# A change to a kernel

A Trainium2 kernel in raw Bass. Each change is traced through the code before it is run; then its result is given, and at the end why.

## The inputs

The reference program's inputs, by name, type and shape:

~~~text
x: float32 [32, 256, 256]
ctx_1024: float32 [32, 120, 256]
L0_attn_input_weights: float32 [256, 256]
L0_attn_xis: float32 [256]
L0_attn_proj_matrix: float32 [256, 256]
L0_xattn_Wq: float32 [256, 256]
L0_xattn_bq: float32 [256]
L0_xattn_Wk: float32 [256, 256]
L0_xattn_bk: float32 [256]
L0_xattn_Wv: float32 [256, 256]
L0_xattn_bv: float32 [256]
L0_xattn_Wo: float32 [256, 256]
L0_xattn_bo: float32 [256]
L0_ffn_cn_w1: float32 [256, 256]
L0_ffn_cn_b1: float32 [256]
L0_ffn_cn_w2: float32 [256, 128]
L0_ffn_cn_b2: float32 [128]
L0_ffn_cn_w3: float32 [128, 64]
L0_ffn_cn_b3: float32 [64]
L0_ffn_cn_w4: float32 [64, 1]
L0_ffn_cn_b4: float32 [1]
L0_ffn_gc_w1: float32 [256, 128]
L0_ffn_gc_b1: float32 [128]
L0_ffn_gc_w2: float32 [128, 64]
L0_ffn_gc_b2: float32 [64]
L0_ffn_gc_w3: float32 [64, 1]
L0_ffn_gc_b3: float32 [1]
L0_ffn_adaptive_range: float32 [1]
L1_attn_W_in: float32 [1024, 256]
L1_attn_conv_w: float32 [512, 1, 4]
L1_attn_conv_b: float32 [512]
L1_attn_A_log: float32 [512, 16]
L1_attn_D: float32 [512]
L1_attn_W_out: float32 [256, 512]
L1_ffn_router_w: float32 [256, 8]
L1_ffn_router_b: float32 [8]
L1_ffn_expert_w: float32 [8, 256, 256]
L1_ffn_expert_b: float32 [8, 256]
~~~

## The kernel

This version passes the check below. Parts that the changes do not touch are left out, as marked.

~~~python
from contextlib import ExitStack
import numpy as np
import concourse.bass as bass
from concourse import mybir
F32 = mybir.dt.float32
BF16 = mybir.dt.bfloat16
ALU = mybir.AluOpType
ACT = mybir.ActivationFunctionType
AX = mybir.AxisListType.X
P = 128
B, S, D = 32, 256, 256
KEYS = 120
HEADS, DK = 16, 16
NB = 2
G = B // NB
T = NB * S
NT = T // P
DC = D // P
HC = HEADS // DC
DV = DK + 1
INNER, STATES, TAPS = 512, 16, 4
IC = INNER // P
PAD = TAPS - 1
EXPERTS = 8
# ... lines 25 to 50 left out
for _name, _n in [("xis", DC), ("bq", DC), ("bk", DC), ("cn_b1", 2), ("cn_b2", 1), ("cn_b3", 1), ("cn_b4", 1),
# ... lines 52 to 63 left out
    "gc_w1": (P, DC * 128), "gc_w2": (P, 64), "gc_w3": (64, P),
    "winT": (P, DC * 2 * INNER), "woutT": (P, IC * D),
    "router_w": (P, DC * EXPERTS), "expert_w": (P, DC * EXPERTS * D), "expert_b": (EXPERTS, D),
    "columns": (P, N_COLUMNS), "rows": (P, N_ROWS), "ident": (P, P),
}
class Signal:
# ... lines 70 to 76 stand in the diff
    def start(self, eng, g):
        self.eng, self.g, self.n = eng, g, 0
    def then(self, ins):
        self.n += 1
        return ins.then_inc(self.sem, 1)
    def settle(self, behind=0):
        self.eng.wait_ge(self.sem, self.at(self.g, self.n - behind))
    def link(self, ins):
        self.then(ins)
        self.settle()
# ... lines 87 to 92 stand in the diff
        def sem(name, per=1, head=0):
            return Signal(ctx.enter_context(nc.semaphore(name)), per, head)
        def chain(name, per):
            return Chain(ctx.enter_context(nc.semaphore(name)), per)
        bank = [ctx.enter_context(nc.psum_tensor(f"bank{i}", [P, 512], F32)) for i in range(8)]
        W = {name: sb("w_" + name, list(shape)) for name, shape in WEIGHTS.items()}
        def col(name, k=0, rows=P):
            at = COLUMNS[name][0] + k
            return W["columns"][0:rows, at:at + 1]
# ... lines 102 to 117 left out
        half_b4 = sb("half_b4", [P, 1])
# ... lines 119 to 123 left out
        head_rows = sb("head_rows16", [2 * HEADS, HEADS, KEYS], BF16)
        ident16 = sb("ident16", [P, P], BF16)
        x0 = sb("x0", [P, NT, D])
        x0T = sb("x0T", [P, DC, T])
        ctxT = sb("ctxT", [P, DC, NB * KEYS])
# ... lines 129 to 134 left out
        vals = sb("vals", [KEYS, NB, HEADS, DV])
        qT = sb("qT", [P, DC, T])
        smax = sb("smax", [P, NT, HEADS])
        smax_hi = sb("smax_hi", [P, NT, 2, HEADS], BF16)
        smax_rest = sb("smax_rest", [P, NT, HEADS])
        smaxT = sb("smaxT", [2 * HEADS, T], BF16)
        probs = sb("probs", [KEYS, 4, 2, S])
        wsum = sb("wsum", [P, NT, HEADS])
        ctxn = feats[:, :, :].rearrange("p c (t h d) -> p (c t) h d", t=2, h=HEADS)
# ... lines 144 to 150 left out
        def in_spare(k, n, rows=P):
            return spare[0:rows, k * NB * S:(k + n) * NB * S]
        h1 = in_spare(0, 2).rearrange("p (b r s) -> p b r s", b=NB, r=2)
        h2 = in_spare(2, 1).rearrange("p (b s) -> p b s", b=NB)
        h3 = in_spare(3, 1, 64).rearrange("p (b s) -> p b s", b=NB)
        gate = in_spare(4, 1).rearrange("p (b s) -> p b s", b=NB)
        couple = in_spare(5, 1).rearrange("p (b s) -> p b s", b=NB)
        turn = sq[:, :, :].rearrange("p c (b s) -> p c b s", b=NB)
        xpad = sb("xpad", [P, IC, NB, PAD + S])
# ... lines 160 to 164 left out
        a_ring = sb("a_ring", [P, RING, NB, S])
        state = sb("state", [P, 3, T])
        ysum = sb("ysum", [P, 2, T])
        yT = xpad[:, :, :, PAD:PAD + S]
        ctxTb = sb("ctxTb", [P, DC, NB * KEYS])
        ctxb = sb("ctxb", [KEYS, NB, D])
# ... lines 171 to 184 left out
        class Norm:
            def __init__(self, name, x, xT):
# ... lines 187 to 191 left out
                self.xT = xT
# ... lines 193 to 198 left out
                if xT is not None:
# ... lines 200 to 204 left out
        n1, n2, n3 = Norm("ln1", x12, x12T), Norm("ln2", x12, x12T), Norm("ln3", x3, x3T)
        n4, n5, n6 = Norm("ln4", x45, x45T), Norm("ln5", x45, x45T), Norm("ln6", x6, None)
        x1b, acc = x12, x6
        loaded_w = sem("loaded_w")
        loaded_x = sem("loaded_x", 3 * 16)
        loaded_ctx = sem("loaded_ctx", 2 * 16)
        stored = sem("stored", 16, 1)
# ... lines 212 to 234 left out
        logits_ready = sem("logits_ready", NB * HEADS // 2)
        probs_ready = sem("probs_ready", NB * HEADS // 2)
        pv_ready = sem("pv_ready", NB * HEADS // 2)
# ... lines 238 to 246 left out
        CYC = 3 * NB
        l1_psum = sem("l1_psum", CYC)
        l1_ready = sem("l1_ready", 2 * CYC)
        l2_psum = sem("l2_psum", CYC)
        l2_ready = sem("l2_ready", CYC)
        l3_psum = sem("l3_psum", CYC)
        l3_ready = sem("l3_ready", CYC)
        l4_psum = sem("l4_psum", CYC)
        gate_ready = sem("gate_ready", CYC)
        cyc_chain = chain("cyc_chain", 3 * CYC)
        z_ready = sem("z_ready", 2 * CYC, 1)
# ... lines 258 to 265 left out
        delta_ready = sem("delta_ready", IC)
        STEPS = IC * STATES
        decay_ready = sem("decay_ready", STEPS)
        scanned = chain("scanned", len(PLAN))
# ... lines 270 to 281 left out
        MOE = NT * EXPERTS // 2
        expert_ready = sem("expert_ready", MOE)
        acc_start = sem("acc_start", 2)
        expert_added = sem("expert_added", 2 * MOE, 1)
# ... lines 286 to 301 left out
        def norm_rstd(a, n, g):
            a.wait_ge(n.var_ready.sem, n.var_ready.at(g, 1))
            a.activation(n.logv[:, :], n.mv[:, :, 1], ACT.Ln, bias=eps[:, :]).then_inc(n.log_ready.sem, 1)
            a.wait_ge(n.log_ready.sem, n.log_ready.at(g, 1))
            a.activation(n.rstd[:, :], n.logv[:, :], ACT.Exp, scale=-0.5).then_inc(n.rstd_ready.sem, 1)
# ... lines 307 to 311 left out
        def norm_turn(pe, n, g, banks):
            for c in range(DC):
                for t in range(NT):
                    pe.wait_ge(n.x_ready.sem, n.x_ready.at(g, t + 1))
                    last = pe.transpose(banks[c][:, t * P:(t + 1) * P], n.x[:, t, c * P:(c + 1) * P], ident[:, :])
                last.then_inc(n.turned.sem, 1)
        def norm_copy(a, n, g, banks):
            for c in range(DC):
                a.wait_ge(n.turned.sem, n.turned.at(g, c + 1))
                a.copy(n.xT[:, c, :], banks[c][:, :]).then_inc(n.xT_ready.sem, 1)
        def tiles(bank_, half=None):
            return bank_[:, :].rearrange("p (t d) -> p t d", t=2)
        OUT = [bank[2], bank[3]]
        TURN = [bank[4], bank[5]]
        MB = [bank[6], bank[7]]
        def added_after(s):
            return 4 * (s // 2) + 3 + s % 2
        block = ctx.enter_context(nc.Block())
        @block.sync
        def _(sp):
# ... lines 332 to 344 stand in the diff
                sp.wait_ge(v_psum.sem, v_psum.at(g, 1))
                sp.sem_inc(held.sem, 1)
                sp.wait_ge(kT_psum.sem, kT_psum.at(g, 1))
                sp.sem_inc(held.sem, 1)
            def back_free(g):
                sp.wait_ge(n5.sub_ready.sem, n5.sub_ready.at(g, 2))
                sp.sem_inc(held.sem, 1)
# ... lines 352 to 369 stand in the diff
            store(G - 1)
            sp.wait_ge(stored.sem, stored.at(G, 0))
        @block.tensor
        def _(pe):
            def mm(o, l, r, start, stop):
                return pe.matmul(o, l, r, start=start, stop=stop)
            def setup():
                pe.wait_ge(loaded_w.sem, 16 * (len(W) + 1))
                pe.wait_ge(const_v.sem, const_v.per)
                pe.wait_ge(const_p.sem, 3)
                for r in range(DC):
                    for c in range(DC):
                        mm(bank[r][:, 0:D], rf_scaled[:, c, r * P:(r + 1) * P], rfwT[:, c, :], c == 0, False)
                    mm(bank[r][:, 0:D], rf_norm[:, r * P:(r + 1) * P], rf_sqsum[:, :], False, True)\
                        .then_inc(const_t.sem, 1)
            def rfs(g):
                pe.wait_ge(loaded_x.sem, loaded_x.at(g, 48))
                pe.wait_ge(sqsum_ready.sem, sqsum_ready.at(g, 1))
                for r in range(DC):
                    for c in range(DC):
                        mm(bank[r][:, :], rf_scaled[:, c, r * P:(r + 1) * P], x0T[:, c, :], c == 0, False)
                    mm(bank[r][:, :], rf_norm[:, r * P:(r + 1) * P], sqsum[:, :], False, True)\
                        .then_inc(dots_ready.sem, 1)
            def project(g, n, ready, lhsT, rhs, k, banks, wait_each=None):
                if wait_each is None:
                    pe.wait_ge(ready.sem, ready.at(g, ready.per))
# ... lines 396 to 401 left out
            def key_values(g):
                pe.wait_ge(feats_ready.sem, feats_ready.at(g, DC))
                for e in range(DC):
                    for c in range(DC):
                        last = mm(bank[0][:, e * 240:(e + 1) * 240], wk[:, c, e * P:(e + 1) * P], ctxT[:, c, :],
                                  c == 0, c == DC - 1)
                last.then_inc(kT_psum.sem, 1)
                for b in range(NB):
                    for c in range(DC):
                        last = mm(bank[1][0:KEYS, b * D:(b + 1) * D], ctxT[:, c, b * KEYS:(b + 1) * KEYS],
                                  wv[:, c, :], c == 0, c == DC - 1)
                last.then_inc(v_psum.sem, 1)
            def queries(g):
                pe.wait_ge(n1.xT_ready.sem, n1.xT_ready.at(g, DC))
                pe.wait_ge(n1.sum_ready.sem, n1.sum_ready.at(g, 2))
                for e in range(DC):
                    for c in range(DC):
                        last = mm(bank[2 + e][:, :], wq[:, c, e * P:(e + 1) * P], n1.xT[:, c, :], c == 0, c == DC - 1)
                    last.then_inc(q_psum.sem, 1)
            def scores(g, s0, s1):
                pe.wait_ge(vals_ready.sem, vals_ready.at(g, NB))
                for s in range(s0, s1):
# ... lines 424 to 429 left out
                    for half in range(2):
                        last = mm(bank[2 * pair + half][:, 0:480], qT[:, e, t * P:(t + 1) * P],
                                  kmask[:, t // 2, e, 4 * half:4 * half + 4, :], True, True)
                    last.then_inc(scores_ready.sem, 1)
            def turn_maxima(g):
                pe.wait_ge(hi_ready.sem, hi_ready.at(g, 1))
                pe.wait_ge(n1.xT_ready.sem, n1.xT_ready.at(g, DC))
                smaxT_bank = bank[4][0:2 * HEADS, 0:T // 2].bitcast(BF16)
# ... lines 438 to 441 left out
            def weigh(g, s):
                b, pair = divmod(s, HEADS // 2)
# ... lines 444 to 447 left out
                for k in range(2):
                    h = 2 * pair + k
                    dst = bank[s % 4][0:KEYS, k * S:(k + 1) * S]
                    mm(dst, kmask[:, b, h // HC, h % HC, :], qT[:, h // HC, b * S:(b + 1) * S], True, False)
                    last = mm(dst, head_rows[:, h, :], smaxT[:, b * S:(b + 1) * S], False, True)
                last.then_inc(logits_ready.sem, 1)
            def mix(g, s):
                b, pair = divmod(s, HEADS // 2)
# ... lines 456 to 458 left out
                for q in range(2):
                    for k in range(2):
                        h = 2 * pair + k
                        last = mm(bank[4 + q][:, h * DV:(h + 1) * DV], probs[:, s % 4, k, q * P:(q + 1) * P],
                                  vals[:, b, h, :], True, True)
                last.then_inc(pv_ready.sem, 1)
            def attend(g, s0, s1):
                for s in range(s0, s1):
                    if s < NB * HEADS // 2:
                        weigh(g, s)
                    if s >= 2:
                        mix(g, s - 2)
            def output(g):
                pe.wait_ge(probs_ready.sem, probs_ready.at(g, NB * HEADS // 2))
                for c in range(DC):
                    for t in range(NT):
                        pe.wait_ge(ctxn_ready.sem, ctxn_ready.at(g, t + 1))
                        last = pe.transpose(bank[c][:, t * P:(t + 1) * P],
                                            ctxn[:, t, c * HC:(c + 1) * HC, :].rearrange("p h d -> p (h d)"),
                                            ident[:, :])
                    last.then_inc(ctxn_turned.sem, 1)
                project(g, n2, ctxnT_ready, ctxnT, wo, DC, OUT)
            def glob(g):
                z = bank[0]
                pe.wait_ge(zsum_ready.sem, zsum_ready.at(g, DC))
                for c in range(DC):
                    last = mm(z[:, 0:NB], gc_w1[:, c, :], zsum[:, c, :], c == 0, c == DC - 1)
                last.then_inc(glob_psum.sem, 1)
                pe.wait_ge(glob_ready.sem, glob_ready.at(g, 1))
# ... lines 488 to 499 stand in the diff
                        for c in range(DC):
# ... lines 501 to 521 stand in the diff
                for t in range(NT):
                    pe.wait_ge(z_ready.sem, z_ready.at(g, 2 * (CYC - NB) + 2 * (t // 2) + 2))
                    for c in range(DC):
                        last = pe.transpose(OUT[t // 2][:, t % 2 * D + c * P:t % 2 * D + (c + 1) * P],
                                            n2.xT[:, c, t * P:(t + 1) * P], ident[:, :])
                    if t % 2:
                        last.then_inc(n3.sub_ready.sem, 1)
            def mamba_in(g, b):
# ... lines 530 to 532 left out
                for j in range(2 * IC):
                    if j >= 2:
                        pe.wait_ge(in_read.sem, in_read.at(g, j - 1))
                    for c in range(DC):
                        last = mm(MB[j % 2][:, :], winT[:, c, j * P:(j + 1) * P], n3.xT[:, c, :], c == 0, c == DC - 1)
# ... lines 538 to 547 left out
            def gated_in(g):
                pe.wait_ge(n4.xT_ready.sem, n4.xT_ready.at(g, DC))
                pe.wait_ge(loaded_ctx.sem, loaded_ctx.at(g, 32))
                for b in range(NB):
                    for c in range(DC):
                        last = mm(MB[0][0:KEYS, b * S:(b + 1) * S], ctxTb[:, c, b * KEYS:(b + 1) * KEYS],
                                  n4.xT[:, c, b * S:(b + 1) * S], c == 0, c == DC - 1)
                last.then_inc(u_psum.sem, 1)
            def gated_out(g, m):
# ... lines 557 to 559 left out
                for t in range(NT):
                    last = mm(MB[t // 2][:, t % 2 * D:t % 2 * D + D], uu[:, t * P:(t + 1) * P],
                              ctxb[:, t // 2, :], True, True)
                    if t % 2:
                        last.then_inc(n5.sub_ready.sem, 1)
            def router(g):
                pe.wait_ge(n5.xT_ready.sem, n5.xT_ready.at(g, DC))
                for t in range(NT):
                    for c in range(DC):
                        last = mm(MB[0][:, t * EXPERTS:(t + 1) * EXPERTS], n5.xT[:, c, t * P:(t + 1) * P],
# ... lines 570 to 582 left out
            def experts(g, s0, s1):
                for s in range(s0, s1):
                    pair, t = s // NT, s % NT
                    if s >= 2:
                        pe.wait_ge(expert_added.sem, expert_added.at(g, added_after(s - 2)))
                    else:
                        pe.wait_ge(acc_start.sem, acc_start.at(g, 2))
                    for c in range(DC):
                        last = mm(MB[s % 2][:, :], n5.xT[:, c, t * P:(t + 1) * P],
                                  expert_w[:, c, pair * 2 * D:(pair + 1) * 2 * D], c == 0, c == DC - 1)
                    last.then_inc(expert_ready.sem, 1)
            def turn(f, m, b):
# ... lines 595 to 604 left out
                if b is not None:
                    norm_turn(pe, n5, b, MB)
                    router(b)
                if f is not None:
                    norm_turn(pe, n1, f, TURN)
                    queries(f)
                if b is not None:
                    expert_bias(b)
                for k in range(4):
                    if f is not None:
                        scores(f, 2 * k, 2 * k + 2)
                    if b is not None:
# ... lines 617 to 641 stand in the diff
                    mamba_out(m)
                    norm_turn(pe, n4, m, [bank[0], bank[1]])
                if f is not None:
                    norm_turn(pe, n3, f, TURN)
            setup()
            dots_ready.start_ahead(pe)
            pe.wait_ge(const_a.sem, 4)
# ... lines 649 to 655 stand in the diff
        def _(v):
            def setup():
                const_v.start(v, 0)
                for k in range(RING):
                    const_v.then(v.memset(a_ring[:, k, :, 0:1], 0.0))
                const_v.then(v.memset(xpad[:, :, :, 0:PAD], 0.0))
# ... lines 662 to 673 left out
                const_v.then(v.tensor_scalar(half_b4[:, :], col("cn_b4"), 0.5, None, ALU.mult))
                const_v.end()
                v.tensor_scalar(half_gb3[:, :], col("gc_b3"), 0.5, None, ALU.mult).then_inc(const_v2.sem, 1)
                v.tensor_scalar(gate_scale[:, :], col("range"), 0.3, col("sign"), ALU.mult, ALU.mult)\
                    .then_inc(const_v2.sem, 1)
                v.tensor_scalar(glob_scale[:, :], col("range"), 0.7, col("sign"), ALU.mult, ALU.mult)\
                    .then_inc(const_v2.sem, 1)
                v.tensor_scalar(base_sign[:, :], col("sign"), 0.1, None, ALU.mult).then_inc(const_v2.sem, 1)
# ... lines 682 to 684 left out
            def ln1_sum(g):
                v.wait_ge(loaded_x.sem, loaded_x.at(g, 48))
                norm_add(v, n1, g, [(tiles(OUT[h]), x0[:, 2 * h:2 * h + 2, :]) for h in range(2)])
                norm_stats(v, n1, g)
            def values(g):
                v.wait_ge(v_psum.sem, v_psum.at(g, 1))
                for b in range(NB):
                    v.tensor_tensor(out=vals[:, b, :, 0:DK],
                                    in0=bank[1][0:KEYS, b * D:(b + 1) * D].rearrange("p (h d) -> p h d", h=HEADS),
                                    in1=row("bv")[0:KEYS, :].rearrange("p (h d) -> p h d", h=HEADS),
                                    op=ALU.add).then_inc(vals_ready.sem, 1)
            def maxima(g, s0, s1):
                for s in range(s0, s1):
                    t, e = divmod(s, DC)
                    v.wait_ge(scores_ready.sem, scores_ready.at(g, s + 1))
                    for half in range(2):
                        h0 = e * HC + 4 * half
                        last = v.tensor_reduce(smax[:, t, h0:h0 + 4],
                                               bank[2 * (s % 2) + half][:, 0:480].rearrange("p (h k) -> p h k", h=4),
# ... lines 704 to 713 left out
            def copy_maxima(g):
                v.wait_ge(smaxT_psum.sem, smaxT_psum.at(g, 1))
                v.tensor_copy(smaxT[:, :], bank[4][0:2 * HEADS, 0:T // 2].bitcast(BF16)).then_inc(smaxT_ready.sem, 1)
            def normalize_context(g, b):
                v.wait_ge(pv_ready.sem, pv_ready.at(g, (b + 1) * HEADS // 2))
                for q in range(2):
                    t = 2 * b + q
                    o = bank[4 + q][:, 0:HEADS * DV].rearrange("p (h d) -> p h d", h=HEADS)
                    att_chain.then(v.reciprocal(wsum[:, t, :], o[:, :, DK]))
                for q in range(2):
                    t = 2 * b + q
                    o = bank[4 + q][:, 0:HEADS * DV].rearrange("p (h d) -> p h d", h=HEADS)
                    v.wait_ge(att_chain.sem, att_chain.at(g, t + 1))
                    v.tensor_tensor(out=ctxn[:, t, :, :], in0=o[:, :, 0:DK],
                                    in1=wsum[:, t, :].unsqueeze(2).to_broadcast([P, HEADS, DK]),
                                    op=ALU.mult).then_inc(ctxn_ready.sem, 1)
            def ln2_sum(g):
                v.wait_ge(x1b_ready.sem, x1b_ready.at(g, 1))
                norm_add(v, n2, g, [(tiles(OUT[h]), x1b[:, 2 * h:2 * h + 2, :]) for h in range(2)])
                norm_stats(v, n2, g)
            def sequence_sums(g):
                for c in range(DC):
                    v.wait_ge(n2.xT_ready.sem, n2.xT_ready.at(g, c + 1))
                    v.tensor_reduce(zsum[:, c, :], n2.xT[:, c, :].rearrange("p (b s) -> p b s", b=NB), AX, ALU.add)\
# ... lines 738 to 743 left out
            def rotate(g, s):
                b = s % NB
                z0 = n2.xT[:, 0, b * S:(b + 1) * S]
                z1 = n2.xT[:, 1, b * S:(b + 1) * S]
                if s == 0:
                    v.wait_ge(base_ready.sem, base_ready.at(g, 1))
                v.wait_ge(gate_ready.sem, gate_ready.at(g, s + 1))
                cyc_chain.link(v.tensor_scalar(couple[:, b, :], gate[:, b, :], gate_scale[:, :], base[:, b:b + 1],
                                               ALU.mult, ALU.add))
                cyc_chain.then(v.tensor_tensor(out=turn[:, 0, b, :], in0=couple[:, b, :], in1=z1, op=ALU.mult))
                cyc_chain.link(v.tensor_tensor(out=turn[:, 1, b, :], in0=couple[:, b, :], in1=z0, op=ALU.mult))
                v.tensor_tensor(out=z0, in0=z0, in1=turn[:, 0, b, :], op=ALU.add).then_inc(z_ready.sem, 1)
                v.tensor_tensor(out=z1, in0=z1, in1=turn[:, 1, b, :], op=ALU.subtract).then_inc(z_ready.sem, 1)
                if s == CYC - 1:
                    cyc_chain.end()
            def ln3_sum(g):
                norm_add(v, n3, g, [(tiles(OUT[h]), n2.x[:, 2 * h:2 * h + 2, :]) for h in range(2)])
                norm_stats(v, n3, g)
            def convolve(g):
                conv_chain.start(v, g)
                for c0 in range(0, IC, 2):
                    v.wait_ge(in_read.sem, in_read.at(g, c0 + 2))
                    for k in range(TAPS):
                        for c in range(c0, c0 + 2):
                            o = conv[:, c, :].rearrange("p (b s) -> p b s", b=NB)
                            x = xpad[:, c, :, k:k + S]
                            w = col("conv_w", c * TAPS + k)
# ... lines 771 to 784 left out
            def step(g, what, c, n):
# ... lines 786 to 798 left out
                elif what == "mul":
                    scanned.then(v.tensor_tensor(out=total, in0=total, in1=res[:, c, :], op=ALU.mult))
                elif what == "out":
                    scanned.then(v.scalar_tensor_tensor(
                        out=yT[:, c, :, :], in0=total.rearrange("p (b s) -> p b s", b=NB), scalar=col("D", c),
                        in1=xc[:, c, :].rearrange("p (b s) -> p b s", b=NB), op0=ALU.add, op1=ALU.mult))
            def states(g, upto):
                if g is None:
                    return
                if scanned.n is None:
                    scanned.start(v, g)
                while scanned.n < upto:
                    step(g, *PLAN[scanned.n])
                if upto == len(PLAN):
                    scanned.end()
                    scanned.n = None
# ... lines 815 to 821 left out
            def ln5_sum(g):
                norm_add(v, n5, g, [(tiles(MB[h]), n4.x[:, 2 * h:2 * h + 2, :]) for h in range(2)])
                norm_stats(v, n5, g)
# ... lines 825 to 856 left out
            def start_sum(g):
                v.wait_ge(stored.sem, stored.at(g, 0))
# ... lines 859 to 863 left out
            def combine(g, s0, s1):
                for s2 in range(s0 // 2, s1 // 2):
                    pair, t0 = s2 // 2, s2 % 2 * 2
                    for e in range(2):
                        for t in (t0, t0 + 1):
                            s = pair * NT + t
                            done = 4 * s2 + 2 * e + (t - t0)
                            if e == 0:
                                v.wait_ge(expert_ready.sem, expert_ready.at(g, s + 1))
                            if e:
                                v.wait_ge(expert_added.sem, expert_added.at(g, done - 1))
                            elif pair:
                                v.wait_ge(expert_added.sem, expert_added.at(g, done - 5))
                            x = 2 * pair + e
                            v.scalar_tensor_tensor(out=acc[:, t, :], in0=MB[s % 2][:, e * D:(e + 1) * D],
                                                   scalar=weight[:, t, x:x + 1], in1=acc[:, t, :], op0=ALU.mult,
                                                   op1=ALU.add).then_inc(expert_added.sem, 1)
            def ln6_stats(g):
                n = n6
                n.chain.start(v, g)
                v.wait_ge(expert_added.sem, expert_added.at(g, 2 * MOE))
# ... lines 885 to 892 left out
            def ln6_apply(g):
                n = n6
                v.wait_ge(n.rstd_ready.sem, n.rstd_ready.at(g, 1))
                for t in range(NT):
                    v.tensor_scalar(n.x[:, t, :], acc[:, t, :], n.mv[:, t, 0:1], n.rstd[:, t:t + 1],
                                    ALU.subtract, ALU.mult).then_inc(n.x_ready.sem, 1)
            def turn_(f, m, b):
# ... lines 900 to 908 stand in the diff
                    norm_apply(v, n5, b)
                if f is not None:
                    values(f)
                    norm_apply(v, n1, f)
                if b is not None:
                    route(b)
                states(m, 4)
                if b is not None:
                    pick_expert(b)
                states(m, 6)
                if b is not None:
                    start_sum(b)
                states(m, 8)
                for k in range(4):
                    if f is not None:
                        maxima(f, 2 * k, 2 * k + 2)
                    if b is not None and k % 2:
                        combine(b, 2 * (k // 2), 2 * (k // 2) + 2)
                if f is not None:
                    negate_maxima(f)
                states(m, 12)
# ... lines 930 to 964 stand in the diff
                    ln6_apply(b)
                if m is not None:
                    ln4_sum(m)
                if f is not None:
                    ln3_sum(f)
                if m is not None:
                    norm_apply(v, n4, m)
                if f is not None:
                    norm_apply(v, n3, f)
            scanned.n = None
            setup()
            expert_added.start_ahead(v)
            z_ready.start_ahead(v)
# ... lines 978 to 984 stand in the diff
        def _(a):
            def nat():
                a.preload_act_table_set("natural_log_exp_and_others")
            def setup():
                nat()
                a.wait_ge(loaded_w.sem, 16 * (len(W) + 1))
                at, n = COLUMNS["A_log"]
                a.activation(decay[:, :], W["columns"][:, at:at + n], ACT.Exp).then_inc(const_a.sem, 1)
                a.wait_ge(const_v.sem, const_v.per)
                a.wait_ge(const_v2.sem, 5)
                for r in range(DC):
                    a.wait_ge(const_t.sem, DC)
                    a.activation(rf_out[:, r, :], bank[r][:, 0:D], ACT.Exp, bias=rf_bias[:, r:r + 1])\
                        .then_inc(const_a.sem, 1)
                a.activation(g1[:, :], eps[:, :].to_broadcast([P, NB]), ACT.Copy).then_inc(const_a.sem, 1)
            def feat(g):
                for r in range(DC):
                    a.wait_ge(dots_ready.sem, dots_ready.at(g, r + 1))
                    a.activation(feats[:, r, :], bank[r][:, :], ACT.Exp, bias=rf_bias[:, r:r + 1])\
                        .then_inc(feats_ready.sem, 1)
            def keys(g):
                a.wait_ge(kT_psum.sem, kT_psum.at(g, 1))
                for e in range(DC):
                    a.activation(kT[:, e, :], bank[0][:, e * 240:(e + 1) * 240], ACT.Identity, bias=col("bk", e))\
                        .then_inc(kT_ready.sem, 1)
            def queries(g):
                for e in range(DC):
                    a.wait_ge(q_psum.sem, q_psum.at(g, e + 1))
                    a.activation(qT[:, e, :], bank[2 + e][:, :], ACT.Identity, bias=col("bq", e))\
                        .then_inc(qT_ready.sem, 1)
            def softmax(g, s0, s1):
                for s in range(s0, s1):
# ... lines 1017 to 1019 left out
                    a.activation(probs[:, s % 4, :, :].rearrange("p k s -> p (k s)"), bank[s % 4][0:KEYS, :],
                                 ACT.Exp, scale=1.0 / np.sqrt(DK)).then_inc(probs_ready.sem, 1)
            def copy_context(g):
                for c in range(DC):
                    a.wait_ge(ctxn_turned.sem, ctxn_turned.at(g, c + 1))
                    a.copy(ctxnT[:, c, :], bank[c][:, :]).then_inc(ctxnT_ready.sem, 1)
            def global_network(g):
                z = bank[0]
                a.wait_ge(glob_psum.sem, glob_psum.at(g, 1))
                a.activation(g1[:, :], z[:, 0:NB], ACT.Gelu, bias=col("gc_b1"), scale=1.0 / S)\
                    .then_inc(glob_ready.sem, 1)
                a.wait_ge(glob_psum.sem, glob_psum.at(g, 2))
                a.activation(g2[:, :], z[0:64, NB:2 * NB], ACT.Gelu, bias=col("gc_b2", 0, 64))\
                    .then_inc(glob_ready.sem, 1)
# ... lines 1034 to 1064 stand in the diff
                        a.preload_act_table_set("silu_and_others")
                    a.wait_ge(in_psum.sem, in_psum.at(g, j + 1))
                    src = MB[j % 2][:, :]
                    if j < IC:
                        a.copy(xpad[:, j, :, PAD:PAD + S], src.rearrange("p (b s) -> p b s", b=NB))\
                            .then_inc(in_read.sem, 1)
                    else:
                        a.activation(res[:, j - IC, :], src, ACT.Silu).then_inc(in_read.sem, 1)
                for c in range(IC):
                    a.wait_ge(conv_ready.sem, conv_ready.at(g, c + 1))
                    a.activation(xc[:, c, :], conv[:, c, :], ACT.Silu, bias=col("conv_b", c)).then_inc(xc_ready.sem, 1)
            def softplus(g):
                a.wait_ge(xc_ready.sem, xc_ready.at(g, IC))
                a.activation(soft[:, :, :], xc[:, :, :], ACT.Exp, scale=-1.0).then_inc(exp_ready.sem, 1)
                a.wait_ge(exp_ready.sem, exp_ready.at(g, 1))
                a.activation(soft[:, :, :], soft[:, :, :], ACT.Ln, bias=1.0).then_inc(soft_ready.sem, 1)
            decays_done = [0]
            def decays(g, upto):
                if g is None:
                    return
                for k in range(decays_done[0], upto):
                    c = k // STATES
                    if k % STATES == 0:
                        a.wait_ge(delta_ready.sem, delta_ready.at(g, c + 1))
                    if k >= RING:
                        a.wait_ge(scanned.sem, scanned.at(g, AFTER["scan", (k - RING) // STATES,
                                                                   (k - RING) % STATES]))
                    a.activation(a_ring[:, k % RING, :, 1:S],
                                 delta[:, c, :].rearrange("p (b s) -> p b s", b=NB)[:, :, 1:S],
                                 ACT.Exp, scale=decay[:, k:k + 1]).then_inc(decay_ready.sem, 1)
                    if k % STATES == 0:
                        a.activation(xc2[:, c % 2, :], xc[:, c, :], ACT.Square).then_inc(xc2_ready.sem, 1)
                decays_done[0] = upto % STEPS
# ... lines 1098 to 1107 left out
            def gelu():
                a.preload_act_table_set("gelu_and_others")
            def turn_(f, m, b):
# ... lines 1111 to 1114 left out
                nat()
# ... lines 1116 to 1126 left out
                if f is not None:
                    norm_copy(a, n1, f, TURN)
                    queries(f)
                decays(m, 4)
                if b is not None:
                    route(b)
                decays(m, 6)
                if b is not None:
# ... lines 1135 to 1165 stand in the diff
                if m is not None:
                    norm_rstd(a, n4, m)
                if f is not None:
                    norm_rstd(a, n3, f)
                if m is not None:
                    norm_copy(a, n4, m, [bank[0], bank[1]])
                if f is not None:
                    norm_copy(a, n3, f, TURN)
            setup()
# ... lines 1175 to 1181 stand in the diff
        def _(p):
            def setup():
                p.wait_ge(loaded_w.sem, 16 * (len(W) + 1))
                for c in range(DC):
                    p.tensor_tensor(out=rf_sq[:, c, :], in0=rfwT[:, c, :], in1=rfwT[:, c, :], op=ALU.mult)\
                        .then_inc(const_p.sem, 1)
# ... lines 1188 to 1192 left out
            def norms(g):
                p.wait_ge(loaded_x.sem, loaded_x.at(g, 48))
                p.wait_ge(dots_ready.sem, dots_ready.at(g, 0))
                p.wait_ge(z_ready.sem, z_ready.at(g, 0))
                sq_chain.start(p, g)
                for c in range(DC):
                    sq_chain.then(p.tensor_tensor(out=sq[:, c, :], in0=x0T[:, c, :], in1=x0T[:, c, :], op=ALU.mult))
# ... lines 1200 to 1221 left out
            def turn_(f, m):
                if f is not None:
                    norms(f)
                if m is not None:
                    deltas(m)
                if f is not None:
                    mask_keys(f)
                    add_bias(f)
            setup()
# ... lines 1231 to 1237 stand in the diff
    w = {k: np.asarray(a) for k, a in w.items()}
    def rows_to_chunks(a):
        k = a.shape[0] // P
        return a.reshape(k, P, -1).transpose(1, 0, 2).reshape(P, -1)
    def as_columns(a, n):
        return a.reshape(n, -1).T if a.size > n else np.broadcast_to(a.reshape(1, n), (P, n))
    def padded(a):
        return np.concatenate([a.reshape(-1, 1), np.zeros((P - a.size, 1), a.dtype)])
    cols = {
        "xis": as_columns(w["L0_attn_xis"], DC), "bq": as_columns(w["L0_xattn_bq"], DC),
        "bk": as_columns(w["L0_xattn_bk"], DC), "cn_b1": as_columns(w["L0_ffn_cn_b1"], 2),
        "cn_b2": as_columns(w["L0_ffn_cn_b2"], 1), "cn_b3": padded(w["L0_ffn_cn_b3"]),
# ... lines 1250 to 1260 left out
    head_rows = np.tile(np.repeat(np.eye(HEADS, dtype=mybir.dt.np(BF16)), KEYS, axis=1), (2, 1)).reshape(2 * HEADS, HEADS, KEYS)
    arrays = {
# ... lines 1263 to 1277 left out
        "xT": x.reshape(G, T, DC, P).transpose(0, 3, 2, 1),
        "ctxT": c.reshape(G, NB * KEYS, DC, P).transpose(0, 3, 2, 1),
        "ctx": c.reshape(G, NB, KEYS, D).transpose(0, 2, 1, 3),
    }
    return {n: np.ascontiguousarray(a) for n, a in arrays.items()}
def kernel(**inputs):
# ... lines 1284 to 1292 left out
    return np.asarray(y).reshape(G, P, NT, D).transpose(0, 2, 1, 3).reshape(B, S, D)
~~~

## The check

Each version is built for the chip and then run in the instruction-level simulator with its race detector on. The run must end, and the outputs must be finite and agree with the reference within bounds. A version can fail by a data race, a semaphore race, a deadlock, NaN or inf, wrong values, a read of memory that it has not written, or a refusal by the build. The simulator fills memory that was never written with NaN and refuses most reads of bytes that still belong to an earlier tile. The race detector takes semaphore waits and drains, with what follows from them, as order. Queue order serves between TensorE's matmuls and transposes, except in the row-tile case below; on another engine it does not order a compute instruction's write after an earlier compute instruction's read, whatever the distance. It also counts as data races, when nothing orders them, two engines on one PSUM bank and 32-partition quadrant, reads included; two matmuls from different row tiles of one tiling mode into one bank and quadrant; and two Pool instructions in which different Q7 cores both read or both write the same 16 partitions, the cores being counted from each operand's start partition. A wait on an engine's compute instruction covers its earlier compute instructions. Most reads of SBUF or PSUM bytes last written under another tensor's name are refused, padding included.

## Change 1, to the kernel above

~~~diff
--- before.py
+++ after.py
@@ -70,7 +70,8 @@
     def __init__(self, sem, per, head=0):
         self.sem, self.per, self.head = sem, per, head
     def at(self, g, n):
-        return g * self.per + n + self.head
+        i, ahead = g if isinstance(g, tuple) else (0, g)
+        return i * self.per + (ahead * self.per + n + self.head)
     def start_ahead(self, eng):
         eng.sem_inc(self.sem, self.head)
 class Chain(Signal):
@@ -87,6 +88,7 @@
     def end(self):
         assert self.n == self.per, (self.n, self.per)
 def program(nc, ins, out):
+    nc.disable_value_cache = True
     with ExitStack() as ctx:
         def sb(name, shape, dt=F32):
             return ctx.enter_context(nc.sbuf_tensor(name, shape, dt))
@@ -332,13 +334,15 @@
             for name in W:
                 sp.dma_start(W[name][:, :], ins[name]).then_inc(loaded_w.sem, 16)
             sp.dma_start(head_rows[:, :, :], ins["head_rows"]).then_inc(loaded_w.sem, 16)
+            def at(tensor, g):
+                return tensor[g[0] + g[1]] if isinstance(g, tuple) else tensor[g]
             def load_front(g):
-                sp.dma_start(x0T[:, :, :], ins["xT"][g]).then_inc(loaded_x.sem, 16)
-                sp.dma_start(x0[:, :, :], ins["x"][g]).then_inc(loaded_x.sem, 16)
-                sp.dma_start(ctxT[:, :, :], ins["ctxT"][g]).then_inc(loaded_x.sem, 16)
+                sp.dma_start(x0T[:, :, :], at(ins["xT"], g)).then_inc(loaded_x.sem, 16)
+                sp.dma_start(x0[:, :, :], at(ins["x"], g)).then_inc(loaded_x.sem, 16)
+                sp.dma_start(ctxT[:, :, :], at(ins["ctxT"], g)).then_inc(loaded_x.sem, 16)
             def load_back(g):
-                sp.dma_start(ctxTb[:, :, :], ins["ctxT"][g]).then_inc(loaded_ctx.sem, 16)
-                sp.dma_start(ctxb[:, :, :], ins["ctx"][g]).then_inc(loaded_ctx.sem, 16)
+                sp.dma_start(ctxTb[:, :, :], at(ins["ctxT"], g)).then_inc(loaded_ctx.sem, 16)
+                sp.dma_start(ctxb[:, :, :], at(ins["ctx"], g)).then_inc(loaded_ctx.sem, 16)
             def front_free(g):
                 sp.wait_ge(n1.sum_ready.sem, n1.sum_ready.at(g, 2))
                 sp.sem_inc(held.sem, 1)
@@ -352,18 +356,18 @@
             def store(g):
                 sp.wait_ge(n6.x_ready.sem, n6.x_ready.at(g, NT))
                 sp.sem_inc(held.sem, 1)
-                sp.dma_start(out[g], n6.x[:, :, :]).then_inc(stored.sem, 16)
+                sp.dma_start(at(out, g), n6.x[:, :, :]).then_inc(stored.sem, 16)
             stored.start_ahead(sp)
             load_front(0)
             load_back(0)
             front_free(0)
             load_front(1)
             with sp.Fori(0, G - 2) as i:
-                front_free(i + 1)
-                load_front(i + 2)
-                back_free(i)
-                load_back(i + 1)
-                store(i)
+                front_free((i, 1))
+                load_front((i, 2))
+                back_free((i, 0))
+                load_back((i, 1))
+                store((i, 0))
             back_free(G - 2)
             load_back(G - 1)
             store(G - 2)
@@ -488,12 +492,12 @@
                 mm(z[0:64, NB:2 * NB], W["gc_w2"][:, :], g1[:, :], True, True).then_inc(glob_psum.sem, 1)
                 pe.wait_ge(glob_ready.sem, glob_ready.at(g, 2))
                 mm(z[:, 2 * NB:3 * NB], W["gc_w3"][:, :], g2[:, :], True, True).then_inc(glob_psum.sem, 1)
-            def cycle(g, k):
-                for b in range(NB):
-                    s = k * NB + b
-                    if k:
+            def layer(g, n, s):
+                b = s % NB
+                if n == 1:
+                    if s >= NB:
                         pe.wait_ge(z_ready.sem, z_ready.at(g, 2 * (s - NB) + 2))
-                    elif b == 0:
+                    elif s == 0:
                         pe.wait_ge(glob_ready.sem, glob_ready.at(g, 3))
                         pe.wait_ge(n2.xT_ready.sem, n2.xT_ready.at(g, DC))
                     for r in range(2):
@@ -501,21 +505,18 @@
                             last = mm(bank[b][:, r * S:(r + 1) * S], cn_w1[:, c, r * P:(r + 1) * P],
                                       n2.xT[:, c, b * S:(b + 1) * S], c == 0, c == DC - 1)
                     last.then_inc(l1_psum.sem, 1)
-                for b in range(NB):
-                    s = k * NB + b
+                elif n == 2:
                     pe.wait_ge(l1_ready.sem, l1_ready.at(g, 2 * s + 2))
-                    if k == 0:
+                    if s < NB:
                         pe.wait_ge(n2.sum_ready.sem, n2.sum_ready.at(g, 2))
                     for c in range(2):
                         last = mm(bank[2 + b][:, 0:S], cn_w2[:, c, :], h1[:, b, c, :], c == 0, c == 1)
                     last.then_inc(l2_psum.sem, 1)
-                for b in range(NB):
-                    s = k * NB + b
+                elif n == 3:
                     pe.wait_ge(l2_ready.sem, l2_ready.at(g, s + 1))
                     mm(bank[2 + b][0:64, S:2 * S], W["cn_w3"][:, :], h2[:, b, :], True, True)\
                         .then_inc(l3_psum.sem, 1)
-                for b in range(NB):
-                    s = k * NB + b
+                else:
                     pe.wait_ge(l3_ready.sem, l3_ready.at(g, s + 1))
                     mm(bank[4 + b][:, 0:S], W["cn_w4"][:, :], h3[:, b, :], True, True).then_inc(l4_psum.sem, 1)
             def rotate_back(g):
@@ -617,25 +618,30 @@
                         experts(b, k, k + 1)
                 if f is not None:
                     turn_maxima(f)
-                for k in range(6):
+                if f is not None:
+                    attend(f, 0, NB * HEADS // 2 + 2)
+                    output(f)
+                if b is not None:
+                    experts(b, 4, 8)
+                if f is not None:
+                    norm_turn(pe, n2, f, TURN)
+                if b is not None:
+                    experts(b, 8, 10)
+                if f is not None:
+                    glob(f)
+                for s in range(CYC):
                     if f is not None:
-                        attend(f, 3 * k, 3 * k + 3)
+                        layer(f, 1, s)
+                        if s:
+                            layer(f, 4, s - 1)
                     if b is not None:
-                        experts(b, 4 + k, 5 + k)
-                if f is not None:
-                    output(f)
-                if b is not None:
-                    experts(b, 10, 13)
-                if f is not None:
-                    norm_turn(pe, n2, f, TURN)
-                    glob(f)
-                    for k in range(3):
-                        cycle(f, k)
-                        if b is not None:
-                            experts(b, 13 + k, 14 + k)
+                        experts(b, 10 + s, 11 + s)
+                    if f is not None:
+                        layer(f, 2, s)
+                        layer(f, 3, s)
+                if f is not None:
+                    layer(f, 4, CYC - 1)
                     rotate_back(f)
-                elif b is not None:
-                    experts(b, 13, MOE)
                 if m is not None:
                     if b is not None:
                         pe.wait_ge(expert_added.sem, expert_added.at(b, 2 * MOE))
@@ -649,7 +655,7 @@
             turn(0, None, None)
             turn(1, 0, None)
             with pe.Fori(0, G - 2) as i:
-                turn(i + 2, i + 1, i)
+                turn((i, 2), (i, 1), (i, 0))
             turn(None, G - 1, G - 2)
             turn(None, None, G - 1)
         @block.vector
@@ -900,9 +906,10 @@
                 share = len(PLAN) // 4
                 if b is not None:
                     gated(b)
-                    ln5_sum(b)
                 if m is not None:
                     convolve(m)
+                if b is not None:
+                    ln5_sum(b)
                 if f is not None:
                     ln1_sum(f)
                 if b is not None:
@@ -930,35 +937,38 @@
                 if f is not None:
                     copy_maxima(f)
                 for k in range(6):
-                    states(m, 12 + 8 * (k + 1))
                     if f is not None and k == 3:
                         att_chain.start(v, f)
                         normalize_context(f, 0)
-                    if b is not None and k % 2:
-                        combine(b, 4 + 2 * (k // 2), 6 + 2 * (k // 2))
+                    states(m, 12 + 12 * (k + 1))
                 if f is not None:
                     normalize_context(f, 1)
                     att_chain.end()
-                states(m, 68)
+                states(m, 88)
                 if f is not None:
                     ln2_sum(f)
-                states(m, 72)
+                if b is not None:
+                    combine(b, 4, 6)
+                states(m, 92)
                 if f is not None:
                     norm_apply(v, n2, f)
-                states(m, 76)
-                if b is not None:
-                    combine(b, 10, 12)
+                if b is not None:
+                    combine(b, 6, 8)
+                states(m, 96)
                 if f is not None:
                     sequence_sums(f)
-                    states(m, 80)
+                if b is not None:
+                    combine(b, 8, 10)
+                states(m, 100)
+                if f is not None:
                     global_base(f)
-                    for s in range(CYC):
+                for s in range(CYC):
+                    if f is not None:
                         rotate(f, s)
-                        states(m, 80 + 8 * (s + 1))
-                        if b is not None and s == 1:
-                            combine(b, 12, 14)
-                if b is not None:
-                    combine(b, 12 if f is None else 14, MOE)
+                    if b is not None and s % 2:
+                        combine(b, 9 + s, 11 + s)
+                    states(m, (102, 104, 112, 116, 120, 124)[s])
+                if b is not None:
                     ln6_stats(b)
                 states(m, len(PLAN))
                 if b is not None:
@@ -978,7 +988,7 @@
             turn_(0, None, None)
             turn_(1, 0, None)
             with v.Fori(0, G - 2) as i:
-                turn_(i + 2, i + 1, i)
+                turn_((i, 2), (i, 1), (i, 0))
             turn_(None, G - 1, G - 2)
             turn_(None, None, G - 1)
         @block.scalar
@@ -1034,31 +1044,27 @@
                 a.wait_ge(glob_psum.sem, glob_psum.at(g, 3))
                 a.activation(gt[:, :], z[:, 2 * NB:3 * NB], ACT.Tanh, bias=half_gb3[:, :], scale=0.5)\
                     .then_inc(glob_ready.sem, 1)
-            def network(g, k):
-                if True:
-                    for b in range(NB):
-                        s = k * NB + b
-                        a.wait_ge(l1_psum.sem, l1_psum.at(g, s + 1))
-                        for r in range(2):
-                            a.activation(h1[:, b, r, :], bank[b][:, r * S:(r + 1) * S], ACT.Gelu,
-                                         bias=col("cn_b1", r)).then_inc(l1_ready.sem, 1)
-                    for b in range(NB):
-                        s = k * NB + b
-                        a.wait_ge(l2_psum.sem, l2_psum.at(g, s + 1))
-                        a.activation(h2[:, b, :], bank[2 + b][:, 0:S], ACT.Gelu, bias=col("cn_b2"))\
-                            .then_inc(l2_ready.sem, 1)
-                    for b in range(NB):
-                        s = k * NB + b
-                        a.wait_ge(l3_psum.sem, l3_psum.at(g, s + 1))
-                        a.activation(h3[:, b, :], bank[2 + b][0:64, S:2 * S], ACT.Gelu, bias=col("cn_b3", 0, 64))\
-                            .then_inc(l3_ready.sem, 1)
-                    for b in range(NB):
-                        s = k * NB + b
-                        a.wait_ge(l4_psum.sem, l4_psum.at(g, s + 1))
-                        if k:
-                            a.wait_ge(z_ready.sem, z_ready.at(g, 2 * (s - NB) + 2))
-                        a.activation(gate[:, b, :], bank[4 + b][:, 0:S], ACT.Tanh, bias=half_b4[:, :], scale=0.5)\
-                            .then_inc(gate_ready.sem, 1)
+            def network(g, n, s):
+                b = s % NB
+                if n == 1:
+                    a.wait_ge(l1_psum.sem, l1_psum.at(g, s + 1))
+                    for r in range(2):
+                        a.activation(h1[:, b, r, :], bank[b][:, r * S:(r + 1) * S], ACT.Gelu,
+                                     bias=col("cn_b1", r)).then_inc(l1_ready.sem, 1)
+                elif n == 2:
+                    a.wait_ge(l2_psum.sem, l2_psum.at(g, s + 1))
+                    a.activation(h2[:, b, :], bank[2 + b][:, 0:S], ACT.Gelu, bias=col("cn_b2"))\
+                        .then_inc(l2_ready.sem, 1)
+                elif n == 3:
+                    a.wait_ge(l3_psum.sem, l3_psum.at(g, s + 1))
+                    a.activation(h3[:, b, :], bank[2 + b][0:64, S:2 * S], ACT.Gelu, bias=col("cn_b3", 0, 64))\
+                        .then_inc(l3_ready.sem, 1)
+                else:
+                    a.wait_ge(l4_psum.sem, l4_psum.at(g, s + 1))
+                    if s >= NB:
+                        a.wait_ge(z_ready.sem, z_ready.at(g, 2 * (s - NB) + 2))
+                    a.activation(gate[:, b, :], bank[4 + b][:, 0:S], ACT.Tanh, bias=half_b4[:, :], scale=0.5)\
+                        .then_inc(gate_ready.sem, 1)
             def mamba_in(g):
                 for j in range(2 * IC):
                     if j == IC:
@@ -1135,31 +1141,32 @@
                     copy_weights(b)
                 decays(m, 8)
                 for k in range(8):
-                    decays(m, 8 + 3 * (k + 1))
+                    decays(m, 8 + 9 * (k + 1) // 2)
                     if f is not None:
                         softmax(f, 2 * k, 2 * k + 2)
-                decays(m, 36)
+                decays(m, 48)
                 if f is not None:
                     copy_context(f)
                     norm_rstd(a, n2, f)
-                decays(m, 44)
                 if f is not None:
                     norm_copy(a, n2, f, TURN)
+                decays(m, 56)
+                if f is not None:
                     gelu()
                     global_network(f)
-                    network(f, 0)
-                    if m is not None:
-                        nat()
-                        decays(m, 52)
-                        gelu()
-                    network(f, 1)
-                    if m is not None:
-                        nat()
-                        decays(m, 60)
-                        gelu()
-                    network(f, 2)
+                    for s in range(CYC):
+                        network(f, 1, s)
+                        if s:
+                            network(f, 4, s - 1)
+                        network(f, 2, s)
+                        network(f, 3, s)
+                        if s == 3 and m is not None:
+                            nat()
+                            decays(m, STEPS)
+                            gelu()
+                    network(f, 4, CYC - 1)
                     nat()
-                if m is not None:
+                elif m is not None:
                     decays(m, STEPS)
                 if b is not None:
                     norm_rstd(a, n6, b)
@@ -1175,7 +1182,7 @@
             turn_(0, None, None)
             turn_(1, 0, None)
             with a.Fori(0, G - 2) as i:
-                turn_(i + 2, i + 1, i)
+                turn_((i, 2), (i, 1), (i, 0))
             turn_(None, G - 1, G - 2)
             turn_(None, None, G - 1)
         @block.gpsimd
@@ -1231,7 +1238,7 @@
             turn_(0, None)
             turn_(1, 0)
             with p.Fori(0, G - 2) as i:
-                turn_(i + 2, i + 1)
+                turn_((i, 2), (i, 1))
             turn_(None, G - 1)
 def host_arrays(x, ctx_1024, **w):
     x, c = np.asarray(x), np.asarray(ctx_1024)
~~~

### Trace

1. Hunks in order.
 - `Signal.at` takes a pair `(i, ahead)`; `nc.disable_value_cache = True` is new.
 - SP: `at(tensor, g)` indexes DRAM by `g[0] + g[1]`; the loop passes pairs.
 - PE: `cycle` becomes `layer(g, n, s)`, one sample at a time, over banks 0 to 5 and the l1 to l4 semaphores. `attend` runs 0 to 18 in one call; experts 4-7, 8-9 and 10-15 move.
 - Vector: `ln5_sum` goes after `convolve`; `states` bounds and `combine` places change.
 - ACT: `network(g, n, s)` follows the same order as `layer`; `decays` bounds change, the last 8 in one batch at `s == 3`.
 - The four other `Fori` bodies pass pairs.

2. `at((i, 1), n)` gives `i*per + (per + n + head)`; the old form gave `(i+1)*per + n + head`. With `l1_ready`, per 12, n 4, i 3: 36 + 16 = 52, and 4*12 + 4 = 52. An integer g gives i = 0, which is the old sum. `"xT"` with `(i, 2)` reads group i+2, at most G-1. The numbers are unchanged. Functions left out may use g in other ways; the printed ones pass it only to `at` or test for None.

3. Does `layer` overwrite a bank still being read? `layer(f, 1, s)` writes bank b. For s >= 2 it waits for `z_ready` 2(s-2)+2, which rotate(s-2) raises after `gate_ready`, itself after the l1 reads of s-2. At s = 0, `glob_ready` 3 closes the Tanh read of bank 0.
 Layer 2 at s = 2 writes bank 2, whose columns S:2S ACT read in stage 3 of s = 0. Layer 4 of s = 0 was issued at trip 1 behind `pe.wait_ge(l3_ready.sem, ...)`, and ACT's increment there covers its earlier l2 read. At s < 2 `n2.sum_ready` guards banks 2 and 3.
 From s = 3 on, layer 4 of s-1 writes bank 4 or 5, last read by Tanh of s-3; the preceding layer 1 waited for z of s-2. Each bank is ordered.

4. Are the SBUF buffers safe in the new order? h1[b] is rewritten by ACT after `l1_psum` s+1; PE issued layer 2 of s-2 earlier, and matmuls complete in program order, as the Trainium skill states for TensorE. The same holds for h2 (layer 3 of s-2) and h3 (layer 4 of s-2, trip s-1). `gate[:, b, :]` keeps its `z_ready` wait for s >= 2. `rotate` rewrites z only after `gate_ready`, behind that sample's layer 1 reads. `rotate_back` waits for z of s = 4 and s = 5 for its two halves, so banks 2 and 3 have been read by then.

5. Do experts, combine and rotate form a cycle? `combine(b, 4, 6)` needs experts 4 and 5, issued after `output`, whose projection `ln2_sum` also needs. Experts 6 and 7 need that combine. `norm_turn(pe, n2, ...)` follows experts 7 and needs `norm_apply`, which precedes `combine(b, 6, 8)`; experts 8 and 9 then follow.
 In the loop, experts 10 needs `added_after(8)` = 19, reached in `combine(b, 8, 10)` before `global_base`. Trip 2: experts 12 needs `combine(b, 10, 12)`, behind rotate(1), whose layer 4 is issued earlier in trip 2. Trip 4: experts 14 needs `combine(b, 12, 14)`, behind rotate(3), whose layer 4 was just issued. At the end, `combine(b, 14, 16)` needs experts 15 from trip 5. No cycle. With f None all sixteen still run.

6. Can `convolve` before `ln5_sum` stall? `convolve` needs `in_read` from ACT's `mamba_in`. `gated_out(g, m)` takes m and writes MB, which suggests that it runs after `mamba_in`, so the sums would be ready later than the convolution. The deciding lines (530-532, 557-559, 595-604) are left out; the printed lines show no cycle.

7. Attention against the decays. Before `normalize_context(f, 0)` Vector has reached states 48 (k = 0, 1, 2 give 24, 36, 48). That needs softmax 0-7, so decays up to 8 + 36//2 = 26. PLAN is left out; taking two steps per state plus two closing ones, 34 per chunk, 48 steps hold about 23 scans. So 26 decays need a ring of only 3. Vector's 23 scans need 23 decays, and ACT can reach 26 without Vector. Before `normalize_context(f, 1)`: decays 44 against states 84, 40 scans. Before `ln2_sum`: decays 48 against 88, 42 scans. These are mild.

8. `decays(m, 56)` precedes `global_network`, and Vector waits in `global_base` after states 100: about 48 scans, so RING >= 8. The passing code had `decays(m, 44)` before `norm_copy`, with Vector held in `sequence_sums` after states 76, about 36 scans; that also asks for about 8. So RING is about 8 or more.

9. Is the batch at `s == 3` met? ACT runs `decays(m, STEPS)` after stage 3 of s = 3. Stage 4 of s = 3 comes later, in trip 4, so rotate(3) cannot finish first. Vector has then done rotate(2) and states 112, the third entry of `(102, 104, 112, ...)`. Steps 102 to 111 hold about five scans of the last chunk, 53 in all, or 54 if scans lead by one. The last decay, k = 63, waits for scan 63 - RING. That is met for a RING of about 11 or more; with a RING of 8 it would wait for scan 55, near step 116, which is behind rotate(3), and ACT and Vector would wait on each other. RING and PLAN are left out, so the printed lines do not settle it. The jump from 104 to 112 just before this batch fits a ring of about 12: 52 scans lie near step 109.

10. Vector's demand the other way: states 112 need at most about 54 decays, and 56 are issued. States 116 onward come after rotate(3), hence after all 64. `decays_done` returns to 0, and no later decays call follows in the turn, because of the `elif`. The last `nat()` restores the table set for `norm_rstd`.

11. Weighing. The riskiest new bank access, layer 4 of s-1 in banks 4 and 5, is closed by `z_ready` through layer 1. No race or wrong count was found. The one open danger is a deadlock at the batch of decays, which depends on the unseen ring depth; the printed step bounds look fitted to a ring deep enough. The forecast is a pass, with deadlock as the main alternative.

Verdict before the run: it passes the check (chance of passing: 63 in 100).

### Result

The version passed the check.

## Why change 1 passed

A near version failed with a data race:

~~~text
RaceCondition: Single-core race (core 0)
WRITE(a_ring) without proper synchronization with prior op READ(a_ring) which is DVE instruction #339, but this WRITE is only synchronized with DVE instructions through #337.
Prior Instruction I-3196 : DVE TensorScalarPtr wait:S[decay_ready]>=57 out=[dt.float32@state_set+1024:[[1536, 128], [1, 512]]] in=[dt.float32@a_ring_set:[[4096, 128], [1, 512]], 0, dt.float32@xc2_set+512:[[1024, 128], [1, 512]]] op0=AluOpType.mult reverse0=False op1=AluOpType.add reverse1=False apply_transpose=False is_tensor_scalar_addr=False is_scalar_tensor_tensor=True is_tensor_tensor_scan=True negate_second_output=False  update:S[scanned]++1
[cut]
~~~

From that version to this one:

~~~diff
--- before.py
+++ after.py
@@ -1167,5 +1167,5 @@
                     network(f, 4, CYC - 1)
                     nat()
-                if m is not None:
+                elif m is not None:
                     decays(m, STEPS)
                 if b is not None:
~~~

The weak place is ACT's `decays`, which ends with `decays_done[0] = upto % STEPS`. STEPS is 4 * 16 = 64. In a turn with both f and m, the batch at `s == 3` calls `decays(m, STEPS)` and leaves the counter at 0. A further call in that turn would start again at k = 0. The `scanned` wait stands under `if k >= RING:`, so the first writes into `a_ring` would have no wait on the scans. `elif m is not None:` keeps that second call out. With f None, only the `elif` call runs, continuing from 56.

The near version had `if m is not None:` there. The message names the read: a scan that waits for `S[decay_ready]>=57`, so k = 56, reading `a_ring` at offset 0. The versions differ only in that call, so the unordered write comes from it, likely its k = 0 activation into slot 0. It is ordered only through DVE #337, and the read is #339. The rule is the check's: the detector takes semaphore waits as order, and ahead of that write ACT waits on nothing that covers that scan.

The message's `a_ring` row of 4096 elements, over NB * S = 512, gives RING = 8. The batch's last decay, k = 63, therefore waits for scan 55. ACT issues it before the gate that rotate(3) needs, so the pass implies that scan 55 lies within `states` bound 112.

On a chip. No chip run of this version is shown, and a pass in the simulator leaves that open.

The trace in hindsight. The deciding step is 10: "no later decays call follows in the turn, because of the `elif`".

Step 9 is false: "53 in all, or 54", "near step 116" and "about 11 or more". RING is 8, and the run ended, so the first 112 steps hold at least 56 scans, scan 55 included. Its claim that a ring of 8 makes ACT and Vector "wait on each other" falls too, as does "a ring of about 12".

Step 10 is false in "at most about 54 decays": states 112 need at least 56.

Step 7's 34 steps per chunk was a guess, as were the scan counts from it. Its "ACT can reach 26 without Vector" is false: with RING 8, each decay from k = 8 on waits for one of Vector's scans. Step 6 rested on left-out lines. The pass settles both doubts about deadlock, in the simulator.

To carry over. When a batch call that wraps a progress counter moves to an earlier place, check that no later call in the same turn can run again from zero, where the ring's reuse wait is skipped for the first slots.
